# A change to a kernel

A Trainium2 kernel in Tile for eight cores. Each change is traced through the code before it is run; then its result is given, and at the end why.

## The inputs

From the reference program:

~~~python
kernel_name = 'mk_recurrent_d1_jaxref_r8_2b962f'
~~~

The reference program's inputs, by name, type and shape, before any split over the cores:

~~~text
L0_attn_x: bfloat16 [16, 256, 128]
L0_attn_wq: bfloat16 [32, 4, 4]
L0_attn_wk: bfloat16 [32, 4, 4]
L0_attn_wv: bfloat16 [32, 4, 4]
L0_attn_wi: bfloat16 [4, 384]
L0_attn_bi: bfloat16 [4]
L0_attn_wf: bfloat16 [4, 384]
L0_attn_bf: bfloat16 [4]
L0_attn_ln_w: bfloat16 [128]
L0_ffn_router_w: bfloat16 [128, 8]
L0_ffn_router_b: bfloat16 [8]
L0_ffn_w1: bfloat16 [8, 128, 1024]
L0_ffn_b1: bfloat16 [8, 1024]
L0_ffn_w2: bfloat16 [8, 512, 128]
L0_ffn_b2: bfloat16 [8, 128]
~~~

## The kernel

This version passes the check below. Lines that stand in the diff are not repeated here, as marked.

~~~python
import concourse.bass as bass
import concourse.tile as tile
from concourse import mybir
BF = mybir.dt.bfloat16
F32 = mybir.dt.float32
F16 = mybir.dt.float16
ALU = mybir.AluOpType
ACTF = mybir.ActivationFunctionType
AX = mybir.AxisListType
def input_shard_spec():
    return {"L0_attn_x": (("core_a", "core_b", "hbm"), None, None)}
def kernel(tc, ins, outs):
# ... lines 13 to 339 stand in the diff
                zb = z_ps[:, 2 * b:2 * b + 2, :]
                tz = wp.tile([128, 2, 128], F32, name=f"tz{b}")
                nc.scalar.activation(tz[:], zb, ACTF.Tanh, scale=0.25)
                w = wp.tile([128, 2, 128], F32, name=f"w{b}")
                V.tensor_tensor(out=w[:], in0=zb, in1=s2[b][:], op=ALU.mult)
                u = wp.tile([128, 2, 128], F32, name=f"u{b}")
                V.scalar_tensor_tensor(out=u[:], in0=tz[:], scalar=1.0, in1=w[:], op0=ALU.add, op1=ALU.mult)
                ol = wp.tile([128, 2, 128], BF, name=f"ol{b}")
                V.tensor_tensor(out=ol[:], in0=u[:], in1=x_sb[:, 2 * b:2 * b + 2, :], op=ALU.add)
                cc.remote_dma_broadcast_einops(every[b][:], ol[:].rearrange("p t d -> p (t d)"), remote_sem=cc.sems[b], repeat="R p f -> S p R f")
            for b in range(2):
                cc.wait_inc(cc.sems[b], 16, acquire=[every[b][:]])
        nc.sync.dma_start(out=out_d[:, :, 0, :], in_=every[0][:])
        nc.scalar.dma_start(out=out_d[:, :, 1, :], in_=every[1][:])
~~~

## The check

Each version is built for the chip and then run in the instruction-level simulator with its race detector on. The run must end, and the outputs must be finite and agree with the reference within bounds. A version can fail by a data race, a semaphore race, a deadlock, NaN or inf, wrong values, a read of memory that it has not written, or a refusal by the build. The simulator fills memory that was never written with NaN and refuses most reads of bytes that still belong to an earlier tile. Tile gives a tile its slot at its first write; tiles of one tag take their slots in the order in which the code first writes them, while other ready work may be reordered; a deadlock over slots is found when the kernel is built.

## Change 1, to the kernel above

~~~diff
--- before.py
+++ after.py
@@ -13,327 +13,422 @@
     nc = tc.nc
     x_d = ins["L0_attn_x"].rearrange("b (p j) d -> p b (j d)", j=2)
     w1_d = ins["L0_ffn_w1"].rearrange("e d f -> d e f")
-    w2_d = ins["L0_ffn_w2"].rearrange("e (p c) d -> p e (c d)", c=4)
+    w2_d = ins["L0_ffn_w2"].rearrange("e (c p) d -> p e c d", c=4)
     out_d = outs[0].rearrange("(r b) (p j) d -> p r b (j d)", b=2, j=2)
+    PE, ACT, POOL, V = nc.tensor, nc.scalar, nc.gpsimd, nc.vector
     with (
         tc.sbuf_pool(name="const", bufs=1) as cp,
         tc.sbuf_pool(name="work", bufs=1) as wp,
         tc.sbuf_pool(name="rot", bufs=3) as rp,
         tc.psum_pool(name="psum", bufs=1) as pp,
     ):
-        bufs = dict(e=3, y=1, z=1, m=1, s=1, h=1)
+        bufs = dict(e=3, a=2, y=1, z=1, h=1)
         def ps(tag, shape, dt=F32):
             return pp.tile(shape, dt, name="ps_" + tag, tag=tag, bufs=bufs[tag])
-        x_sb = wp.tile([128, 4, 128], BF, name="x_sb")
+        def ct_(shape, dt, name):
+            return cp.tile(shape, dt, name=name)
+        def wt_(shape, dt, name):
+            return wp.tile(shape, dt, name=name)
+        def iota(t, pattern, base, cm):
+            POOL.iota(t, pattern=pattern, base=base, channel_multiplier=cm, allow_small_or_imprecise_dtypes=True)
+        def vcmp(out, in0, s, op):
+            V.tensor_scalar(out=out, in0=in0, scalar1=s, scalar2=None, op0=op)
+        def mm(out, lhsT, rhs, start=True, stop=True, **kw):
+            PE.matmul(out, lhsT=lhsT, rhs=rhs, start=start, stop=stop, **kw)
+        def acc(out, lhsT, rhs):
+            PE.matmul(out, lhsT=lhsT, rhs=rhs, start=False, stop=True, skip_group_check=True)
+        ms = tc.manual_schedule()
+        ms.__enter__()
+        ACT.preload_act_table_set("natural_log_exp_and_others")
+        x_sb = wt_([128, 4, 128], BF, "x_sb")
         nc.sync.dma_start(out=x_sb[:].rearrange("p (b j) d -> p b (j d)", j=2), in_=x_d)
-        rw = cp.tile([128, 8], BF, name="rw")
-        nc.scalar.dma_start(out=rw[:], in_=ins["L0_ffn_router_w"][:, :])
-        rb = cp.tile([128, 8], BF, name="rb")
+        rw = ct_([128, 8], BF, "rw")
+        nc.sync.dma_start(out=rw[:], in_=ins["L0_ffn_router_w"][:, :])
+        rb = ct_([128, 8], BF, "rb")
         nc.sync.dma_start(out=rb[:], in_=ins["L0_ffn_router_b"][:].unsqueeze(0).broadcast_to([128, 8]))
-        wqkv = cp.tile([128, 3, 4], BF, name="wqkv")
+        wqkv = ct_([128, 3, 4], BF, "wqkv")
         for i, k in enumerate(("L0_attn_wq", "L0_attn_wk", "L0_attn_wv")):
-            (nc.scalar if i < 2 else nc.sync).dma_start(out=wqkv[:, i, :], in_=ins[k].rearrange("h o i -> (h o) i"))
-        nc.scalar.preload_act_table_set("natural_log_exp_and_others")
-        b1p = cp.tile([128, 1024], BF, name="b1p")
-        wg = cp.tile([128, 385], BF, name="wg")
-        b2p = cp.tile([128, 128], BF, name="b2p")
-        nc.vector.memset(wg[:], 0.0)
-        nc.vector.memset(b1p[:], 0.0)
-        nc.vector.memset(b2p[:], 0.0)
-        def iota(t, pattern, base, cm):
-            nc.gpsimd.iota(t, pattern=pattern, base=base, channel_multiplier=cm, allow_small_or_imprecise_dtypes=True)
-        d0 = cp.tile([128, 128], F32, name="d0")
+            nc.sync.dma_start(out=wqkv[:, i, :], in_=ins[k].rearrange("h o i -> (h o) i"))
+        wg = ct_([128, 385], BF, "wg")
+        b1p = ct_([128, 128], BF, "b1p")
+        b2z = ct_([128, 4, 128], BF, "b2z")
+        w1 = ct_([128, 8, 1024], BF, "w1")
+        w2 = ct_([128, 8, 4, 128], BF, "w2")
+        lnw = ct_([128, 128], BF, "lnw")
+        onesm = ct_([128, 128], BF, "onesm")
+        V.memset(onesm[:], 1.0 / 128)
+        V.memset(wg[:], 0.0)
+        epst = ct_([128, 1], F32, "epst")
+        V.memset(epst[:], 1e-5)
+        V.memset(b1p[:], 0.0)
+        d0 = ct_([128, 128], F32, "d0")
         iota(d0[:], [[1, 128]], 0, -1)
         for i, k in enumerate(("i", "f")):
-            nc.gpsimd.dma_start(out=wg[4 * i:4 * i + 4, 0:384], in_=ins["L0_attn_w" + k][:, :])
-            nc.gpsimd.dma_start(out=wg[4 * i:4 * i + 4, 384:385], in_=ins["L0_attn_b" + k][:].unsqueeze(1))
-        d4 = cp.tile([128, 128], F32, name="d4")
+            POOL.dma_start(out=wg[4 * i:4 * i + 4, 0:384], in_=ins["L0_attn_w" + k][:, :])
+        for i, k in enumerate(("i", "f")):
+            POOL.dma_start(out=wg[4 * i:4 * i + 4, 384:385], in_=ins["L0_attn_b" + k][:].unsqueeze(1))
+        rev = ct_([128, 4, 8], F32, "rev")
+        iota(rev[:], [[0, 4], [-1, 8]], 8, 0)
+        d4 = ct_([128, 128], F32, "d4")
         iota(d4[:].rearrange("p (a b) -> p a b", b=4), [[4, 32], [0, 4]], 0, -1)
-        d32 = cp.tile([128, 128], F32, name="d32")
+        d32 = ct_([128, 128], F32, "d32")
         iota(d32[:].rearrange("p (a b) -> p a b", b=32), [[32, 4], [0, 32]], 0, -1)
-        rev = cp.tile([128, 4, 8], F32, name="rev")
-        iota(rev[:], [[0, 4], [-1, 8]], 8, 0)
-        ecol = cp.tile([128, 4, 8], BF, name="ecol")
+        ecol = ct_([128, 4, 8], BF, "ecol")
         iota(ecol[:], [[0, 4], [1, 8]], 0, 0)
-        iota_s = cp.tile([128, 1024], F16, name="iota_s")
+        iota_s = ct_([128, 1024], F16, "iota_s")
         iota(iota_s[:], [[1, 1024]], 0, 0)
-        iota_p = cp.tile([128, 8], F32, name="iota_p")
+        iota_p = ct_([128, 8], F32, "iota_p")
         iota(iota_p[:], [[128, 8]], 0, 1)
-        w1 = cp.tile([128, 8, 1024], BF, name="w1")
-        w2 = cp.tile([128, 8, 512], BF, name="w2")
         nc.sync.dma_start(out=w1[:, 0:2, :], in_=w1_d[:, 0:2, :])
-        nc.sync.dma_start(out=b1p[0:8, :], in_=ins["L0_ffn_b1"][:, :])
-        nc.sync.dma_start(out=w2[:, 0:2, :], in_=w2_d[:, 0:2, :])
-        nc.sync.dma_start(out=b2p[0:8, :], in_=ins["L0_ffn_b2"][:, :])
-        for i in range(1, 4):
+        nc.sync.dma_start(out=b1p[0:64, :], in_=ins["L0_ffn_b1"].rearrange("e (r p) -> (e r) p", p=128))
+        nc.sync.dma_start(out=w2[:, 0:2, :, :], in_=w2_d[:, 0:2, :, :])
+        nc.sync.dma_start(out=w1[:, 2:4, :], in_=w1_d[:, 2:4, :])
+        V.memset(b2z[:], 0.0)
+        for t in range(4):
+            nc.sync.dma_start(out=b2z[8 * t:8 * t + 8, t, :], in_=ins["L0_ffn_b2"][:, :])
+        nc.sync.dma_start(out=w2[:, 2:4, :, :], in_=w2_d[:, 2:4, :, :])
+        for i in range(2, 4):
             nc.sync.dma_start(out=w1[:, 2 * i:2 * i + 2, :], in_=w1_d[:, 2 * i:2 * i + 2, :])
-            nc.sync.dma_start(out=w2[:, 2 * i:2 * i + 2, :], in_=w2_d[:, 2 * i:2 * i + 2, :])
-        lnw = cp.tile([128, 128], BF, name="lnw")
+            nc.sync.dma_start(out=w2[:, 2 * i:2 * i + 2, :, :], in_=w2_d[:, 2 * i:2 * i + 2, :, :])
         nc.sync.dma_start(out=lnw[:], in_=ins["L0_attn_ln_w"][:].unsqueeze(0).broadcast_to([128, 128]))
-        V = nc.vector
-        epst = cp.tile([128, 1], F32, name="epst")
-        V.memset(epst[:], 1e-5)
-        onesm = cp.tile([128, 128], BF, name="onesm")
-        V.memset(onesm[:], 1.0 / 128)
-        ones = cp.tile([128, 128], BF, name="ones")
+        ident = ct_([128, 128], BF, "ident")
+        vcmp(ident[:], d0[:], 0.0, ALU.is_equal)
+        upper = ct_([128, 128], BF, "upper")
+        vcmp(upper[:], d0[:], 0.0, ALU.is_gt)
+        ones = ct_([128, 128], BF, "ones")
         V.memset(ones[:], 1.0)
-        zeros = cp.tile([128, 128], BF, name="zeros")
-        V.memset(zeros[:], 0.0)
-        pw = cp.tile([128, 8], F32, name="pw")
-        V.memset(pw[:], -0.5)
-        ohp = wp.tile([128, 7, 8], BF, name="ohp")
+        ohp = wt_([128, 7, 8], BF, "ohp")
         V.memset(ohp[:, 0:3, :], 0.0)
-        wgt = cp.tile([128, 2, 132], BF, name="wgt")
+        wgt = ct_([128, 2, 132], BF, "wgt")
         V.memset(wgt[:], 0.0)
-        va = wp.tile([128, 4, 4, 33], BF, name="va")
-        V.memset(va[:, :, :, 32:33], 1.0)
-        cts = []
-        for i in range(4):
-            ct = wp.tile([128, 2, 256], BF, name=f"ct{i}")
-            V.memset(ct[:, 1, 0:128], 0.0)
-            cts.append(ct)
-        def vcmp(out, in0, s, op):
-            V.tensor_scalar(out=out, in0=in0, scalar1=s, scalar2=None, op0=op)
-        ident = cp.tile([128, 128], BF, name="ident")
-        vcmp(ident[:], d0[:], 0.0, ALU.is_equal)
-        upper = cp.tile([128, 128], BF, name="upper")
-        vcmp(upper[:], d0[:], 0.0, ALU.is_gt)
-        identf = cp.tile([128, 8], F32, name="identf")
-        vcmp(identf[:], d0[:, 0:8], 0.0, ALU.is_equal)
-        ident16 = cp.tile([128, 128], F16, name="ident16")
-        vcmp(ident16[:], d0[:], 0.0, ALU.is_equal)
-        id2 = cp.tile([128, 8], BF, name="id2")
-        V.tensor_scalar(out=id2[:], in0=d0[:, 0:8], scalar1=0.0, scalar2=2.0, op0=ALU.is_equal, op1=ALU.mult)
-        bd = cp.tile([128, 128], BF, name="bd")
+        cm_ps = ps("y", [128, 8])
+        mm(cm_ps[:], onesm[:], rw[:])
+        xT_ps = ps("e", [128, 512], BF)
+        for t in range(4):
+            PE.transpose(xT_ps[:, 128 * t:128 * t + 128], x_sb[:, t, :], ident[:])
+        xT = wt_([128, 512], BF, "xT")
+        ACT.copy(xT[:], xT_ps[:])
+        st = wt_([128, 4, 6], F32, "st")
+        mv = wt_([128, 4, 2], F32, "mv")
+        rwc = ct_([128, 8], F32, "rwc")
+        rwh = ct_([128, 2, 8], BF, "rwh")
+        V.bn_stats(out=st[:, 0, :], in_=x_sb[:, 0, :])
+        V.bn_stats(out=st[:, 1, :], in_=x_sb[:, 1, :])
+        V.tensor_tensor(out=rwc[:], in0=rw[:], in1=cm_ps[:], op=ALU.subtract)
+        V.bn_stats(out=st[:, 2, :], in_=x_sb[:, 2, :])
+        V.tensor_copy(out=rwh[:, 0, :], in_=rwc[:])
+        V.bn_stats(out=st[:, 3, :], in_=x_sb[:, 3, :])
+        for t in range(3):
+            V.bn_aggr(out=mv[:, t, :], in_=st[:, t, :])
+        V.tensor_tensor(out=rwh[:, 1, :], in0=rwc[:], in1=rwh[:, 0, :], op=ALU.subtract)
+        V.bn_aggr(out=mv[:, 3, :], in_=st[:, 3, :])
+        lnv = wt_([128, 4], F32, "lnv")
+        ACT.activation(lnv[:].unsqueeze(2), mv[:, :, 1:2], ACTF.Ln, bias=epst[:])
+        sd = wt_([128, 4], F32, "sd")
+        ACT.activation(sd[:], lnv[:], ACTF.Exp, scale=0.5)
+        rstd = wt_([128, 4], F32, "rstd")
+        ACT.activation(rstd[:], lnv[:], ACTF.Exp, scale=-0.5)
+        lg_ps = ps("y", [128, 4, 8])
+        for t in range(4):
+            for hl in range(2):
+                mm(lg_ps[:, t, :], xT[:, 128 * t:128 * t + 128], rwh[:, hl, :], start=(hl == 0), stop=(hl == 1))
+        bd = ct_([128, 128], BF, "bd")
         vcmp(bd[:], d4[:], 0.0, ALU.is_le)
+        xn = wt_([128, 4, 128], BF, "xn")
+        def norm_v(t):
+            V.tensor_scalar(out=xn[:, t, :], in0=x_sb[:, t, :], scalar1=mv[:, t, 0:1], scalar2=rstd[:, t:t + 1], op0=ALU.subtract, op1=ALU.mult)
+        nmr = wt_([128, 4], F32, "nmr")
+        def norm_a(t):
+            ACT.activation(xn[:, t, :], x_sb[:, t, :], ACTF.Identity, scale=rstd[:, t:t + 1], bias=nmr[:, t:t + 1])
+        lg = wt_([128, 4, 8], F32, "lg")
+        V.tensor_tensor(out=lg[:], in0=rb[:].unsqueeze(1).broadcast_to([128, 4, 8]), in1=sd[:].unsqueeze(2).broadcast_to([128, 4, 8]), op=ALU.mult)
+        V.scalar_tensor_tensor(out=nmr[:].unsqueeze(2), in0=mv[:, :, 0:1], scalar=-1.0, in1=rstd[:].unsqueeze(2), op0=ALU.mult, op1=ALU.mult)
+        norm_a(2)
+        norm_a(3)
+        V.tensor_tensor(out=lg[:], in0=lg[:], in1=lg_ps[:], op=ALU.add)
+        norm_v(0)
+        mx = wt_([128, 4], F32, "mx")
+        V.tensor_reduce(out=mx[:], in_=lg[:], axis=AX.X, op=ALU.max)
+        norm_v(1)
+        ge = wt_([128, 4, 8], F32, "ge")
+        V.tensor_tensor(out=ge[:], in0=lg[:], in1=mx[:].unsqueeze(2).broadcast_to([128, 4, 8]), op=ALU.is_ge)
         V.scalar_tensor_tensor(out=bd[:], in0=d4[:], scalar=-3.0, in1=bd[:], op0=ALU.is_ge, op1=ALU.mult)
-        pc = cp.tile([128, 128], BF, name="pc")
-        vcmp(pc[:], d32[:], 0.0, ALU.is_le)
-        V.scalar_tensor_tensor(out=pc[:], in0=d32[:], scalar=-31.0, in1=pc[:], op0=ALU.is_ge, op1=ALU.mult)
-        V.scalar_tensor_tensor(out=pc[:], in0=pc[:], scalar=-1.0 / 32, in1=ident[:], op0=ALU.mult, op1=ALU.add)
-        cm_ps = ps("y", [128, 8])
-        nc.tensor.matmul(cm_ps[:], lhsT=onesm[:], rhs=rw[:], start=True, stop=True)
-        rwc = cp.tile([128, 8], F32, name="rwc")
-        V.tensor_tensor(out=rwc[:], in0=rw[:], in1=cm_ps[:], op=ALU.subtract)
-        rwh = cp.tile([128, 2, 8], BF, name="rwh")
-        V.tensor_copy(out=rwh[:, 0, :], in_=rwc[:])
-        V.tensor_tensor(out=rwh[:, 1, :], in0=rwc[:], in1=rwh[:, 0, :], op=ALU.subtract)
-        xT_ps = ps("e", [128, 512], BF)
-        for t in range(4):
-            nc.tensor.transpose(xT_ps[:, 128 * t:128 * t + 128], x_sb[:, t, :], ident[:])
-        xT = wp.tile([128, 512], BF, name="xT")
-        nc.scalar.copy(xT[:], xT_ps[:])
-        st = wp.tile([128, 4, 6], F32, name="st")
-        mv = wp.tile([128, 4, 2], F32, name="mv")
-        for t in range(4):
-            V.bn_stats(out=st[:, t, :], in_=x_sb[:, t, :])
-        for t in range(4):
-            V.bn_aggr(out=mv[:, t, :], in_=st[:, t, :])
-        lnv = wp.tile([128, 4], F32, name="lnv")
-        nc.scalar.activation(lnv[:].unsqueeze(2), mv[:, :, 1:2], ACTF.Ln, bias=epst[:])
-        sd = wp.tile([128, 4], F32, name="sd")
-        nc.scalar.activation(sd[:], lnv[:], ACTF.Exp, scale=0.5)
-        rstd = wp.tile([128, 4], F32, name="rstd")
-        nc.scalar.activation(rstd[:], lnv[:], ACTF.Exp, scale=-0.5)
-        lg_ps = ps("y", [128, 4, 8])
-        for t in range(4):
-            for hl in range(2):
-                nc.tensor.matmul(lg_ps[:, t, :], lhsT=xT[:, 128 * t:128 * t + 128], rhs=rwh[:, hl, :], start=(hl == 0), stop=(hl == 1))
-        lg = wp.tile([128, 4, 8], F32, name="lg")
-        V.tensor_tensor(out=lg[:], in0=rb[:].unsqueeze(1).broadcast_to([128, 4, 8]), in1=sd[:].unsqueeze(2).broadcast_to([128, 4, 8]), op=ALU.mult)
-        V.tensor_tensor(out=lg[:], in0=lg[:], in1=lg_ps[:], op=ALU.add)
-        mx = wp.tile([128, 4], F32, name="mx")
-        V.tensor_reduce(out=mx[:], in_=lg[:], axis=AX.X, op=ALU.max)
-        ge = wp.tile([128, 4, 8], F32, name="ge")
-        V.tensor_tensor(out=ge[:], in0=lg[:], in1=mx[:].unsqueeze(2).broadcast_to([128, 4, 8]), op=ALU.is_ge)
         V.tensor_tensor(out=ge[:], in0=ge[:], in1=rev[:], op=ALU.mult)
-        mx2 = wp.tile([128, 4], F32, name="mx2")
-        V.tensor_reduce(out=mx2[:], in_=ge[:], axis=AX.X, op=ALU.max)
-        oh = ohp[:, 3:7, :]
-        V.tensor_tensor(out=oh, in0=rev[:], in1=mx2[:].unsqueeze(2).broadcast_to([128, 4, 8]), op=ALU.is_equal)
-        xn = wp.tile([128, 4, 128], BF, name="xn")
-        for t in range(4):
-            nc.gpsimd.tensor_scalar(out=xn[:, t, :], in0=x_sb[:, t, :], scalar1=mv[:, t, 0:1], scalar2=rstd[:, t:t + 1], op0=ALU.subtract, op1=ALU.mult)
-        rk_ps = ps("y", [128, 4, 8])
-        nc.tensor.matmul(rk_ps[:], lhsT=ones[:], rhs=ecol[:], start=True, stop=False)
-        nc.tensor.matmul(rk_ps[:], lhsT=upper[:], rhs=oh, start=False, stop=False)
-        for i in range(3):
-            nc.tensor.matmul(rk_ps[:], lhsT=ones[:], rhs=ohp[:, i:i + 4, :], start=False, stop=(i == 2))
-        pv = wp.tile([128, 4, 8], F32, name="pv")
-        V.tensor_tensor(out=pv[:], in0=rk_ps[:], in1=oh, op=ALU.mult)
-        pos = wp.tile([128, 4], F32, name="pos")
-        V.tensor_reduce(out=pos[:], in_=pv[:], axis=AX.X, op=ALU.add)
-        pm = [wp.tile([128, 1024], BF, name=f"pm{t}") for t in range(4)]
-        xg = [wp.tile([128, 512], BF, name=f"xg{hf}") for hf in range(2)]
-        for hf in range(2):
-            hs = slice(512 * hf, 512 * hf + 512)
-            for t in range(4):
-                vcmp(pm[t][:, hs], iota_s[:, hs], pos[:, t:t + 1], ALU.is_equal)
-            g_ps = ps("e", [128, 512])
-            for t in range(4):
-                nc.tensor.matmul(g_ps[:], lhsT=xn[:, t, :], rhs=pm[t][:, hs], start=(t == 0), stop=(t == 3))
-            V.tensor_copy(out=xg[hf][:, 0:256], in_=g_ps[:, 0:256])
-            nc.scalar.copy(xg[hf][:, 256:512], g_ps[:, 256:512])
-        wbd = cp.tile([128, 3, 128], BF, name="wbd")
-        for i in range(3):
+        wbd = ct_([128, 3, 128], BF, "wbd")
+        def mk_wbd(i):
             V.tensor_tensor(
                 out=wbd[:, i, :].rearrange("p (h i) -> p h i", i=4),
                 in0=wqkv[:, i:i + 1, :].broadcast_to([128, 32, 4]), in1=bd[:].rearrange("p (h i) -> p h i", i=4), op=ALU.mult)
-        at_ps = ps("m", [128, 2, 128])
-        nc.tensor.matmul(at_ps[:, 0, :], lhsT=wbd[:, 1, :], rhs=wbd[:, 0, :], start=True, stop=True)
-        nc.tensor.matmul(at_ps[:, 1, :], lhsT=wbd[:, 2, :], rhs=pc[:], start=True, stop=True)
-        at_sb = cp.tile([128, 2, 128], BF, name="at_sb")
-        nc.scalar.mul(at_sb[:, 0, :], at_ps[:, 0, :], 32.0 ** -0.5)
-        nc.scalar.copy(at_sb[:, 1, :], at_ps[:, 1, :])
-        wgt_ps = ps("h", [128, 8])
+        mk_wbd(0)
+        mx2 = wt_([128, 4], F32, "mx2")
+        V.tensor_reduce(out=mx2[:], in_=ge[:], axis=AX.X, op=ALU.max)
+        mk_wbd(1)
+        oh = ohp[:, 3:7, :]
+        V.tensor_tensor(out=oh, in0=rev[:], in1=mx2[:].unsqueeze(2).broadcast_to([128, 4, 8]), op=ALU.is_equal)
+        mk_wbd(2)
+        pc = ct_([128, 128], BF, "pc")
+        vcmp(pc[:], d32[:], 0.0, ALU.is_le)
+        wgt_ps = ps("h", [128, 10])
         for i in range(3):
-            nc.tensor.matmul(wgt_ps[:], lhsT=wg[:, 128 * i:128 * i + 128], rhs=ident[:, 0:8], start=(i == 0), stop=(i == 2))
-        nc.scalar.copy(wgt[:, :, 4:8], wgt_ps[:].rearrange("p (g h) -> p g h", g=2))
-        gsel = cp.tile([128, 2, 32, 4], BF, name="gsel")
+            mm(wgt_ps[:, 0:8], wg[:, 128 * i:128 * i + 128], ident[:, 0:8], start=(i == 0), stop=(i == 2))
+        gsel = ct_([128, 2, 32, 4], BF, "gsel")
         for g in range(2):
-            V.tensor_copy(out=gsel[:, g, :, :], in_=ident[:, 4 * g:4 * g + 4].unsqueeze(1).broadcast_to([128, 32, 4]))
-        gb_ps = ps("h", [128, 2])
+            POOL.tensor_copy(out=gsel[:, g, :, :], in_=ident[:, 4 * g:4 * g + 4].unsqueeze(1).broadcast_to([128, 32, 4]))
         for g in range(2):
-            nc.tensor.matmul(gb_ps[:, g:g + 1], lhsT=gsel[:, g, :, :].rearrange("p a b -> p (a b)"), rhs=wg[:, 384:385], start=True, stop=True)
-        gb = cp.tile([128, 2], F32, name="gb")
-        nc.scalar.copy(gb[:], gb_ps[:])
-        gam = cp.tile([128, 128], F32, name="gam")
-        nc.gpsimd.tensor_scalar(out=gam[:], in0=lnw[:], scalar1=1.0, scalar2=0.25, op0=ALU.add, op1=ALU.mult)
-        xnT_ps = ps("s", [128, 512], BF)
-        for t in range(4):
-            nc.tensor.transpose(xnT_ps[:, 128 * t:128 * t + 128], xn[:, t, :], ident[:])
-        xnT = wp.tile([128, 512], BF, name="xnT")
-        nc.scalar.copy(xnT[:].rearrange("d (b p j) -> d b j p", b=2, j=2), xnT_ps[:].rearrange("d (b j p) -> d b j p", b=2, j=2))
-        g_ps = ps("h", [128, 2, 256])
+            mm(wgt_ps[:, 8 + g:9 + g], gsel[:, g, :, :].rearrange("p a b -> p (a b)"), wg[:, 384:385])
+        ACT.copy(wgt[:, :, 4:8], wgt_ps[:, 0:8].rearrange("p (g h) -> p g h", g=2))
+        gb = ct_([128, 2], F32, "gb")
+        ACT.copy(gb[:], wgt_ps[:, 8:10])
+        xnT_ps = ps("a", [128, 512], BF)
+        for t in (2, 3, 0, 1):
+            PE.transpose(xnT_ps[:, 128 * t:128 * t + 128], xn[:, t, :], ident[:])
+        xnT = wt_([128, 512], BF, "xnT")
+        ACT.copy(xnT[:].rearrange("d (b p j) -> d b j p", b=2, j=2), xnT_ps[:].rearrange("d (b j p) -> d b j p", b=2, j=2))
+        rk_ps = ps("y", [128, 4, 8])
+        mm(rk_ps[:], ones[:], ecol[:], start=True, stop=False)
+        mm(rk_ps[:], upper[:], oh, start=False, stop=False)
+        for i in range(3):
+            mm(rk_ps[:], ones[:], ohp[:, i:i + 4, :], start=False, stop=(i == 2))
+        pv = wt_([128, 4, 8], F32, "pv")
+        pos = wt_([128, 4], F32, "pos")
+        for t in range(4):
+            V.scalar_tensor_tensor(out=pv[:, t, :], in0=rk_ps[:, t, :], scalar=0.0, in1=oh[:, t, :], op0=ALU.add, op1=ALU.mult, accum_out=pos[:, t:t + 1])
+        pm = [wt_([128, 1024], BF, f"pm{t}") for t in range(4)]
+        def onehot(t, hf):
+            hs = slice(512 * hf, 512 * hf + 512)
+            vcmp(pm[t][:, hs], iota_s[:, hs], pos[:, t:t + 1], ALU.is_equal)
+        onehot(0, 0)
+        onehot(1, 0)
+        V.scalar_tensor_tensor(out=pc[:], in0=d32[:], scalar=-31.0, in1=pc[:], op0=ALU.is_ge, op1=ALU.mult)
+        onehot(2, 0)
+        V.scalar_tensor_tensor(out=pc[:], in0=pc[:], scalar=-1.0 / 32, in1=ident[:], op0=ALU.mult, op1=ALU.add)
+        onehot(3, 0)
+        pos16 = wt_([128, 4], F16, "pos16")
+        V.tensor_copy(out=pos16[:], in_=pos[:])
+        gt_ps = ps("e", [128, 2, 256])
         for g in (1, 0):
             for b in range(2):
-                nc.tensor.matmul(g_ps[:, g, :], lhsT=wgt[:, g, 4 - 4 * b:132 - 4 * b], rhs=xnT[:, 256 * b:256 * b + 256], start=(b == 0), stop=(b == 1))
-        y_ps = ps("m", [128, 512])
-        nc.tensor.matmul(y_ps[:], lhsT=at_sb[:, 0, :], rhs=xnT[:], start=True, stop=True)
-        yk = wp.tile([128, 512], BF, name="yk")
-        nc.scalar.copy(yk[:], y_ps[:])
-        v_ps = ps("s", [128, 4, 4, 32])
-        for t in range(4):
-            nc.tensor.matmul(v_ps[:, t, :, :], lhsT=xnT[:, 128 * t:128 * t + 128], rhs=at_sb[:, 1, :], start=True, stop=True)
-        V.tensor_copy(out=va[:, :, :, 0:32], in_=v_ps[:])
-        lf = wp.tile([128, 256], F32, name="lf")
-        nc.scalar.activation(lf[:], g_ps[:, 1, :], ACTF.Abs, bias=gb[:, 1:2])
-        nc.scalar.activation(lf[:], lf[:], ACTF.Exp, scale=-1.0)
-        nc.scalar.activation(lf[:], lf[:], ACTF.Ln, bias=1.0)
-        nc.scalar.preload_act_table_set("exp_and_others")
-        mf = wp.tile([128, 256], F32, name="mf")
-        V.tensor_scalar(out=mf[:], in0=g_ps[:, 1, :], scalar1=gb[:, 1:2], scalar2=0.0, op0=ALU.add, op1=ALU.min)
-        igb = wp.tile([128, 256], F32, name="igb")
-        V.tensor_scalar(out=igb[:], in0=g_ps[:, 0, :], scalar1=gb[:, 0:1], scalar2=None, op0=ALU.add)
-        cs = wp.tile([128, 256], F32, name="cs")
+                mm(gt_ps[:, g, :], wgt[:, g, 4 - 4 * b:132 - 4 * b], xnT[:, 256 * b:256 * b + 256], start=(b == 0), stop=(b == 1))
+        at_ps = ps("h", [128, 2, 128])
+        mm(at_ps[:, 0, :], wbd[:, 1, :], wbd[:, 0, :])
+        lf = wt_([128, 256], F32, "lf")
+        ACT.activation(lf[:], gt_ps[:, 1, :], ACTF.Abs, bias=gb[:, 1:2])
+        ACT.activation(lf[:], lf[:], ACTF.Exp, scale=-1.0)
+        ACT.activation(lf[:], lf[:], ACTF.Ln, bias=1.0)
+        ACT.preload_act_table_set("exp_and_others")
+        xg = [wt_([128, 512], BF, f"xg{hf}") for hf in range(2)]
+        xg_ps = [None, None]
+        def gather(hf):
+            xg_ps[hf] = ps("e", [128, 512])
+            for t in range(4):
+                mm(xg_ps[hf][:], xn[:, t, :], pm[t][:, 512 * hf:512 * hf + 512], start=(t == 0), stop=(t == 3))
+        gather(0)
+        mm(at_ps[:, 1, :], wbd[:, 2, :], pc[:])
+        ACT.copy(xg[0][:, 0:256], xg_ps[0][:, 0:256])
+        at_sb = ct_([128, 2, 128], BF, "at_sb")
+        ACT.mul(at_sb[:, 0, :], at_ps[:, 0, :], 32.0 ** -0.5)
+        ACT.copy(at_sb[:, 1, :], at_ps[:, 1, :])
+        mf = wt_([128, 256], F32, "mf")
+        V.tensor_scalar(out=mf[:], in0=gt_ps[:, 1, :], scalar1=gb[:, 1:2], scalar2=0.0, op0=ALU.add, op1=ALU.min)
+        V.tensor_copy(out=xg[0][:, 256:512], in_=xg_ps[0][:, 256:512])
+        cs = wt_([128, 256], F32, "cs")
         V.tensor_tensor_scan(out=cs[:], data0=mf[:], data1=lf[:], initial=0.0, op0=ALU.add, op1=ALU.subtract)
-        an = wp.tile([128, 2, 256], F32, name="an")
+        an = wt_([128, 2, 256], F32, "an")
+        igb = wt_([128, 256], F32, "igb")
+        V.tensor_scalar(out=igb[:], in0=gt_ps[:, 0, :], scalar1=gb[:, 0:1], scalar2=None, op0=ALU.add)
         V.tensor_tensor(out=an[:, 0, :], in0=cs[:], in1=igb[:], op=ALU.subtract)
-        nm = wp.tile([128, 256], BF, name="nm")
+        nm = wt_([128, 256], BF, "nm")
         V.tensor_tensor_scan(out=nm[:], data0=an[:, 0, :], data1=an[:, 0, :], initial=3e38, op0=ALU.min, op1=ALU.min)
-        V.tensor_tensor(out=an[:, 1, :], in0=nm[:], in1=cs[:], op=ALU.subtract)
+        ident16 = ct_([128, 128], F16, "ident16")
+        POOL.tensor_copy(out=ident16[:], in_=ident[:])
+        va = wt_([128, 4, 4, 33], BF, "va")
+        POOL.memset(va[:, :, :, 32:33], 1.0)
+        cts = []
+        for i in range(2):
+            c = wt_([128, 2, 512], BF, f"ct{i}")
+            POOL.memset(c[:, :, 0:128], 0.0)
+            cts.append(c)
+        pw = ct_([128, 8], F32, "pw")
+        POOL.memset(pw[:], -0.5)
+        gam = ct_([128, 128], F32, "gam")
+        POOL.tensor_scalar(out=gam[:], in0=lnw[:], scalar1=1.0, scalar2=0.25, op0=ALU.add, op1=ALU.mult)
+        identf = ct_([128, 8], F32, "identf")
+        V.tensor_copy(out=identf[:], in_=ident[:, 0:8])
+        ag, acts, ysb, pts = {}, {}, {}, {}
+        z_ps = ps("z", [128, 4, 128])
+        def hidden(e, g):
+            h_ps = ps("e", [128, 4, 128])
+            r = 8 * e + 4 * g
+            mm(h_ps[:], b1p[:], ident[:, r:r + 4].unsqueeze(2).broadcast_to([128, 4, 128]))
+            xe = xg[e // 4][:, 128 * (e % 4):128 * (e % 4) + 128]
+            for c in range(4):
+                acc(h_ps[:, c, :], w1[:, e, 512 * g + 128 * c:512 * g + 128 * c + 128], xe)
+            ag[e, g] = h_ps
+        def glu(e):
+            th = rp.tile([128, 4, 128], F32, name="th")
+            ACT.activation(th[:], ag[e, 1][:], ACTF.Tanh, scale=0.5)
+            ac = rp.tile([128, 4, 128], BF, name="ac")
+            V.scalar_tensor_tensor(out=ac[:], in0=th[:], scalar=1.0, in1=ag[e, 0][:], op0=ALU.add, op1=ALU.mult)
+            acts[e] = ac
+        def mask(e):
+            p_e = rp.tile([128, 512], BF, name="p_e")
+            vcmp(p_e[:], pb[:], iota_p[:, e:e + 1], ALU.is_equal)
+            pts[e] = p_e
+        def project(e):
+            y_ps = ym[:, 0:128]
+            for c in range(4):
+                mm(y_ps, acts[e][:, c, :], w2[:, e, c, :], start=(c == 0), stop=(c == 3))
+            y_sb = rp.tile([128, 128], BF, name="y_sb")
+            ACT.copy(y_sb[:], y_ps)
+            ysb[e] = y_sb
+        def scatter(e):
+            for t in range(4):
+                acc(z_ps[:, t, :], pts[e][:, 128 * t:128 * t + 128], ysb[e][:])
+        s2, hacc, sbank = [None, None], [None, None], {}
+        def scores(b, hp):
+            s0, s1 = ps("a", [128, 2, 256]), ps("a", [128, 512])
+            o = 256 * b
+            m_v = [s1[:, 256:512], ym[:, 128:384]]
+            for hh in range(2):
+                r = 4 * b + 2 * hp + hh
+                mm(m_v[hh], ident[:, r:r + 1].broadcast_to([128, 128]), nm[:])
+            for hh in range(2):
+                h = 2 * hp + hh
+                hs = slice(32 * h, 32 * h + 32)
+                mm(s0[:, hh, :], yk[hs, o:o + 128], xnT[hs, o:o + 256])
+                mm(s1[:, 128 * hh:128 * hh + 128], yk[hs, o + 128:o + 256], xnT[hs, o + 128:o + 256])
+            sbank[b, hp] = s0, s1, m_v
+        def decay(b, hp):
+            s0, s1, m_v = sbank[b, hp]
+            d0_ = rp.tile([128, 2, 256], F32, name="dm0")
+            d1_ = rp.tile([128, 2, 128], F32, name="dm1")
+            for hh in range(2):
+                bh = 4 * b + 2 * hp + hh
+                ACT.activation(d0_[:, hh, :], m_v[hh], ACTF.Exp, bias=aT[:, 0, bh:bh + 1])
+                ACT.activation(d1_[:, hh, :], m_v[hh][:, 128:256], ACTF.Exp, bias=aT[:, 1, bh:bh + 1])
+            ct = cts[(2 * b + hp) % 2]
+            V.scalar_tensor_tensor(out=ct[:, :, 256:512], in0=d0_[:], scalar=1e38, in1=s0[:], op0=ALU.min, op1=ALU.mult)
+            V.scalar_tensor_tensor(out=ct[:, :, 128:256], in0=d1_[:], scalar=1e38, in1=s1[:, 0:256].rearrange("p (h s) -> p h s", h=2), op0=ALU.min, op1=ALU.mult)
+            dg = ct[:, :, 128:384].rearrange("p h (k s) -> p h k s", k=2)
+            POOL.affine_select(out=dg, in_=dg, pattern=[[0, 2], [0, 2], [1, 128]], compare_op=ALU.is_ge, fill=0.0, base=0, channel_multiplier=-1)
+        def values(b, hp):
+            if hp == 0:
+                hacc[b] = ps("h", [128, 2, 4, 33])
+            for hh in range(2):
+                h = 2 * hp + hh
+                ct = cts[(2 * b + hp) % 2][:, hh, :]
+                for j in range(2):
+                    mm(hacc[b][:, j, h, :], ct[:, 256 + j:512:2], va[:, 2 * b, h, :], start=True, stop=False)
+                    mm(hacc[b][:, j, h, :], ct[:, j:256:2], va[:, 2 * b + 1, h, :], start=False, stop=True)
+        def normalise(b):
+            hsb = wt_([128, 2, 4, 33], F32, f"hsb{b}")
+            ACT.copy(hsb[:], hacc[b][:])
+            sq = wt_([128, 2, 4, 32], F32, f"sq{b}")
+            ACT.square(sq[:], hsb[:, :, :, 0:32])
+            n = wt_([128, 2, 4], F32, f"nn{b}")
+            n1 = n[:].unsqueeze(3)
+            V.scalar_tensor_tensor(out=n1, in0=hsb[:, :, :, 32:33], scalar=-1.0, in1=nmx[:, :, 4 * b:4 * b + 4].unsqueeze(3), op0=ALU.mult, op1=ALU.max)
+            V.tensor_tensor(out=n1, in0=n1, in1=hsb[:, :, :, 32:33], op=ALU.max)
+            V.tensor_scalar(out=n[:], in0=n[:], scalar1=1e-8, scalar2=1e-5 ** 0.5, op0=ALU.add, op1=ALU.mult)
+            vs = wt_([128, 2, 4], F32, f"vs{b}")
+            V.tensor_reduce(out=vs[:], in_=sq[:], axis=AX.X, op=ALU.add)
+            n2 = wt_([128, 2, 4], F32, f"n2{b}")
+            V.tensor_tensor(out=n2[:], in0=n[:], in1=n[:], op=ALU.mult)
+            V.scalar_tensor_tensor(out=n2[:], in0=vs[:], scalar=1.0 / 32, in1=n2[:], op0=ALU.mult, op1=ALU.add)
+            rs = wt_([128, 2, 4], F32, f"rs{b}")
+            POOL.tensor_tensor(out=rs[:].rearrange("p a b -> p (a b)"), in0=n2[:].rearrange("p a b -> p (a b)"), in1=pw[:], op=ALU.pow)
+            hn = wt_([128, 2, 4, 32], F32, f"hn{b}")
+            POOL.tensor_tensor(out=hn[:], in0=hsb[:, :, :, 0:32], in1=rs[:].unsqueeze(3).broadcast_to([128, 2, 4, 32]), op=ALU.mult)
+            s2b = wt_([128, 2, 128], F32, f"s2{b}")
+            POOL.tensor_tensor(out=s2b[:], in0=hn[:].rearrange("p a b c -> p a (b c)"), in1=gam[:].unsqueeze(1).broadcast_to([128, 2, 128]), op=ALU.mult)
+            s2[b] = s2b
+        y_ps = ps("a", [128, 512])
+        mm(y_ps[:], at_sb[:, 0, :], xnT[:])
+        yk = wt_([128, 512], BF, "yk")
+        ACT.copy(yk[:], y_ps[:])
+        v_ps = ps("a", [128, 4, 4, 32])
+        for t in range(4):
+            mm(v_ps[:, t, :, :], xnT[:, 128 * t:128 * t + 128], at_sb[:, 1, :])
+        pb_ps = ps("y", [128, 512])
+        for t in range(4):
+            mm(pb_ps[:, 128 * t:128 * t + 128], pos16[:, t:t + 1].broadcast_to([128, 128]), ident16[:])
+        hidden(0, 1)
+        hidden(0, 0)
+        ACT.copy(va[:, :, :, 0:32], v_ps[:])
         t_ps = ps("h", [128, 2, 2, 8])
         for j in range(2):
-            nc.tensor.matmul(t_ps[:, 0, j, :], lhsT=an[:, 0, 128 * j:128 * j + 128], rhs=identf[:], start=True, stop=True)
+            mm(t_ps[:, 0, j, :], an[:, 0, 128 * j:128 * j + 128], identf[:])
+        aT = wt_([128, 2, 8], F32, "aT")
+        V.tensor_scalar(out=aT[:], in0=t_ps[:, 0, :, :], scalar1=-1.0, scalar2=None, op0=ALU.mult)
+        V.tensor_tensor(out=an[:, 1, :], in0=nm[:], in1=cs[:], op=ALU.subtract)
+        glu(0)
+        pb = wt_([128, 512], F16, "pb")
+        ACT.copy(pb[:], pb_ps[:])
+        ohT_ps = ps("y", [32, 128], BF)
+        PE.transpose(ohT_ps[:], oh.rearrange("p t e -> p (t e)"), ident[:])
+        ohT = wt_([128, 128], BF, "ohT")
+        POOL.memset(ohT[:], 0.0)
+        ACT.mul(ohT[0:32, :], ohT_ps[:], 2.0)
+        ym = ps("y", [128, 512])
+        scores(0, 0)
+        decay(0, 0)
+        mask(0)
+        hidden(1, 1)
         for j in range(2):
-            nc.tensor.matmul(t_ps[:, 1, j, :], lhsT=an[:, 1, j:256:2], rhs=identf[:], start=True, stop=True)
-        aT = wp.tile([128, 2, 8], F32, name="aT")
-        V.tensor_scalar(out=aT[:], in0=t_ps[:, 0, :, :], scalar1=-1.0, scalar2=None, op0=ALU.mult)
-        nmx = wp.tile([128, 2, 8], F32, name="nmx")
-        nc.scalar.activation(nmx[:], t_ps[:, 1, :, :], ACTF.Exp)
-        pos16 = wp.tile([128, 4], F16, name="pos16")
-        V.tensor_copy(out=pos16[:], in_=pos[:])
-        pb_ps = ps("e", [128, 512])
-        for t in range(4):
-            nc.tensor.matmul(pb_ps[:, 128 * t:128 * t + 128], lhsT=pos16[:, t:t + 1].broadcast_to([128, 128]), rhs=ident16[:], start=True, stop=True)
-        pb = wp.tile([128, 512], F16, name="pb")
-        nc.scalar.copy(pb[:], pb_ps[:])
-        s2 = [None, None]
-        hacc = [None, None]
-        def attend(b, hp):
-            if hp == 0:
-                hacc[b] = ps("h", [128, 2, 4, 33])
-            h_ps = hacc[b]
-            m_ps = ps("m", [128, 2, 256])
-            for hh in range(2):
-                r = 4 * b + 2 * hp + hh
-                nc.tensor.matmul(m_ps[:, hh, :], lhsT=ident[:, r:r + 1].broadcast_to([128, 128]), rhs=nm[:], start=True, stop=True)
-            for hh in range(2):
-                h = 2 * hp + hh
-                bh = 4 * b + h
-                s_ps = ps("s", [128, 384])
-                hs = slice(32 * h, 32 * h + 32)
-                o = 256 * b
-                nc.tensor.matmul(s_ps[:, 0:256], lhsT=yk[hs, o:o + 128], rhs=xnT[hs, o:o + 256], start=True, stop=True)
-                nc.tensor.matmul(s_ps[:, 256:384], lhsT=yk[hs, o + 128:o + 256], rhs=xnT[hs, o + 128:o + 256], start=True, stop=True)
-                dm = rp.tile([128, 384], F32, name="dm")
-                nc.scalar.activation(dm[:, 0:256], m_ps[:, hh, :], ACTF.Exp, bias=aT[:, 0, bh:bh + 1])
-                nc.scalar.activation(dm[:, 256:384], m_ps[:, hh, 128:256], ACTF.Exp, bias=aT[:, 1, bh:bh + 1])
-                ct = cts[bh % 4]
-                V.scalar_tensor_tensor(out=ct[:, 0, :], in0=dm[:, 0:256], scalar=1e38, in1=s_ps[:, 0:256], op0=ALU.min, op1=ALU.mult)
-                V.scalar_tensor_tensor(out=ct[:, 1, 128:256], in0=dm[:, 256:384], scalar=1e38, in1=s_ps[:, 256:384], op0=ALU.min, op1=ALU.mult)
-                for k in range(2):
-                    dg = ct[:, k, 128 * k:128 * k + 128]
-                    nc.gpsimd.affine_select(out=dg, in_=dg, pattern=[[1, 128]], compare_op=ALU.is_ge, fill=0.0, base=0, channel_multiplier=-1)
-                for j in range(2):
-                    nc.tensor.matmul(h_ps[:, j, h, :], lhsT=ct[:, 0, j:256:2], rhs=va[:, 2 * b, h, :], start=True, stop=False)
-                    nc.tensor.matmul(h_ps[:, j, h, :], lhsT=ct[:, 1, j:256:2], rhs=va[:, 2 * b + 1, h, :], start=False, stop=True)
-        def normalise(b):
-            hsb = wp.tile([128, 2, 4, 33], F32, name=f"hsb{b}")
-            nc.scalar.copy(hsb[:], hacc[b][:])
-            sq = wp.tile([128, 2, 4, 32], F32, name=f"sq{b}")
-            nc.gpsimd.tensor_tensor(out=sq[:], in0=hsb[:, :, :, 0:32], in1=hsb[:, :, :, 0:32], op=ALU.mult)
-            vs = wp.tile([128, 2, 4], F32, name=f"vs{b}")
-            V.tensor_reduce(out=vs[:], in_=sq[:], axis=AX.X, op=ALU.add)
-            nn = wp.tile([128, 2, 4], F32, name=f"nn{b}")
-            V.scalar_tensor_tensor(out=nn[:].unsqueeze(3), in0=hsb[:, :, :, 32:33], scalar=-1.0, in1=nmx[:, :, 4 * b:4 * b + 4].unsqueeze(3), op0=ALU.mult, op1=ALU.max)
-            V.tensor_tensor(out=nn[:].unsqueeze(3), in0=nn[:].unsqueeze(3), in1=hsb[:, :, :, 32:33], op=ALU.max)
-            n1 = wp.tile([128, 2, 4], F32, name=f"n1{b}")
-            V.tensor_scalar(out=n1[:], in0=nn[:], scalar1=1e-8, scalar2=1e-5 ** 0.5, op0=ALU.add, op1=ALU.mult)
-            n2 = wp.tile([128, 2, 4], F32, name=f"n2{b}")
-            V.tensor_tensor(out=n2[:], in0=n1[:], in1=n1[:], op=ALU.mult)
-            vv = wp.tile([128, 2, 4], F32, name=f"vv{b}")
-            V.scalar_tensor_tensor(out=vv[:], in0=vs[:], scalar=1.0 / 32, in1=n2[:], op0=ALU.mult, op1=ALU.add)
-            rs = wp.tile([128, 2, 4], F32, name=f"rs{b}")
-            nc.gpsimd.tensor_tensor(out=rs[:].rearrange("p a b -> p (a b)"), in0=vv[:].rearrange("p a b -> p (a b)"), in1=pw[:], op=ALU.pow)
-            hn = wp.tile([128, 2, 4, 32], F32, name=f"hn{b}")
-            nc.gpsimd.tensor_tensor(out=hn[:], in0=hsb[:, :, :, 0:32], in1=rs[:].unsqueeze(3).broadcast_to([128, 2, 4, 32]), op=ALU.mult)
-            s2b = wp.tile([128, 2, 128], F32, name=f"s2{b}")
-            nc.gpsimd.tensor_tensor(out=s2b[:], in0=hn[:].rearrange("p a b c -> p a (b c)"), in1=gam[:].unsqueeze(1).broadcast_to([128, 2, 128]), op=ALU.mult)
-            s2[b] = s2b
-        z_ps = ps("z", [128, 4, 128])
-        nc.tensor.matmul(z_ps[:], lhsT=zeros[:], rhs=xnT[:], start=True, stop=True)
-        def expert(e):
-            p_e = rp.tile([128, 512], BF, name="p_e")
-            vcmp(p_e[:], pb[:], iota_p[:, e:e + 1], ALU.is_equal)
-            xe = xg[e // 4][:, 128 * (e % 4):128 * (e % 4) + 128]
-            w1v = w1[:, e, :].rearrange("d (g p c) -> d g c p", g=2, c=4)
-            b1v = b1p[:].rearrange("e (g p c) -> e g c p", g=2, c=4)
-            ag = []
-            for g in (1, 0):
-                h_ps = ps("e", [128, 4, 128])
-                for c in range(4):
-                    nc.tensor.matmul(h_ps[:, c, :], lhsT=w1v[:, g, c, :], rhs=xe, start=True, stop=False)
-                    nc.tensor.matmul(h_ps[:, c, :], lhsT=b1v[:, g, c, :], rhs=ident[:, e:e + 1].broadcast_to([128, 128]), start=False, stop=True)
-                ag.append(h_ps)
-            th = rp.tile([128, 4, 128], F32, name="th")
-            nc.scalar.activation(th[:], ag[0][:], ACTF.Tanh, scale=0.5)
-            ac = rp.tile([128, 4, 128], BF, name="ac")
-            V.scalar_tensor_tensor(out=ac[:], in0=th[:], scalar=1.0, in1=ag[1][:], op0=ALU.add, op1=ALU.mult)
-            y_ps = ps("y", [128, 128])
-            nc.tensor.matmul(y_ps[:], lhsT=id2[:, e:e + 1].broadcast_to([128, 128]), rhs=b2p[:], start=True, stop=False)
-            for c in range(4):
-                nc.tensor.matmul(y_ps[:], lhsT=ac[:, c, :], rhs=w2[:, e, 128 * c:128 * c + 128], start=False, stop=(c == 3))
-            y_sb = rp.tile([128, 128], BF, name="y_sb")
-            nc.scalar.copy(y_sb[:], y_ps[:])
-            for t in range(4):
-                nc.tensor.matmul(z_ps[:, t, :], lhsT=p_e[:, 128 * t:128 * t + 128], rhs=y_sb[:], start=False, stop=True, skip_group_check=True)
-        for e in range(8):
-            if e < 4:
-                attend(e // 2, e % 2)
-                if e % 2:
-                    normalise(e // 2)
-            expert(e)
+            mm(t_ps[:, 1, j, :], an[:, 1, j:256:2], identf[:])
+        nmx = wt_([128, 2, 8], F32, "nmx")
+        ACT.activation(nmx[:], t_ps[:, 1, :, :], ACTF.Exp)
+        hidden(1, 0)
+        glu(1)
+        mm(z_ps[:], ohT[:], b2z[:].rearrange("p t d -> p (t d)"))
+        project(0)
+        scores(0, 1)
+        decay(0, 1)
+        scatter(0)
+        for t in range(4):
+            onehot(t, 1)
+        mask(1)
+        values(0, 0)
+        gather(1)
+        ACT.copy(xg[1][:, 0:256], xg_ps[1][:, 0:256])
+        V.tensor_copy(out=xg[1][:, 256:512], in_=xg_ps[1][:, 256:512])
+        hidden(2, 1)
+        hidden(2, 0)
+        glu(2)
+        project(1)
+        scores(1, 0)
+        decay(1, 0)
+        scatter(1)
+        mask(2)
+        values(0, 1)
+        normalise(0)
+        hidden(3, 1)
+        hidden(3, 0)
+        glu(3)
+        project(2)
+        scores(1, 1)
+        decay(1, 1)
+        scatter(2)
+        mask(3)
+        values(1, 0)
+        hidden(4, 1)
+        hidden(4, 0)
+        glu(4)
+        project(3)
+        scatter(3)
+        mask(4)
+        values(1, 1)
+        normalise(1)
+        for e in range(5, 8):
+            hidden(e, 1)
+            hidden(e, 0)
+            glu(e)
+            project(e - 1)
+            scatter(e - 1)
+            mask(e)
+        project(7)
+        scatter(7)
+        ms.__exit__(None, None, None)
         every = [wp.tile([128, 8, 256], BF, name=f"every{b}") for b in range(2)]
         with tc.collective(replica_groups=[list(range(8))], shared_outs=[t[:] for t in every], sems=2) as cc:
             for b in range(2):
~~~

### Trace

1. Hunk walk.
 - w2 layout becomes `"e (c p) d -> p e c d"`; w1 is sliced contiguously; `b1p` becomes [128,128].
 - PSUM tags become `e=3, a=2, y=1, z=1, h=1`. All code up to the collective sits inside `tc.manual_schedule()`.
 - Loads move to the sync queue; constants are reordered; `b2z` and `ohT` replace `id2`/`b2p`/`zeros`.
 - `norm_a`/`norm_v` replace the GpSimd normalisation; `pos` comes from `accum_out`.
 - `gb` shares `wgt_ps`; `cts` shrinks from four tiles to two of [128,2,512].
 - `hidden`, `glu`, `mask`, `project`, `scatter` replace `expert`; `scores`, `decay`, `values` replace `attend`. In `scores` two heads share the banks `s0` and `s1`.

2. PSUM budget: 3+2+1+1+1 = 8 banks. The largest tile is 512 fp32 = 2048 bytes; `hacc` is 2·4·33·4 = 1056 bytes. It fits exactly.

3. Weight index change. Hidden unit f = 512g + 128c + p comes from `w1[:, e, 512 * g + 128 * c:...]`. `b1p` row 8e+4g+c, column p, holds b1[e, 128(4g+c)+p], the same f. For e=7, g=1, c=3 the row is 63, inside `b1p[0:64, :]`; rows 64–127 are zeroed. `w2[p,e,c,:]` is row 128c+p. In the w2 load the e stride (512·128) is four c strides (128·128), so those dims fold and the DMA has three. Consistent.

4. b2 path. `ohT` row 8t+e holds 2·oh for token tile t, and `b2z[8 * t:8 * t + 8, t, :]` holds b2 only in block t. The product is 2·b2 of the chosen expert, as `id2` gave before. `V.memset(b2z[:], 0.0)` precedes the four DMAs, and `POOL.memset(ohT[:], 0.0)` precedes the ACT write of rows 0–31. The matmul into `z_ps` with start precedes `scatter(0)`, so bits are set and scatters add.

5. Tag e, 3 slots: `xT_ps`, `gt_ps`, `xg_ps[0]`, h(0,1), h(0,0), h(1,1), h(1,0), `xg_ps[1]`, h(2,1).
 - h(0,0) needs `xg_ps[0]` freed; its two copies stand earlier.
 - h(1,0) and `xg_ps[1]` need the pair of expert 0 freed; `glu(0)` stands earlier.
 - h(2,1) and h(2,0) need expert 1's pair freed; `glu(1)` stands earlier.
 - In the last trip, h(7,*) follows `glu(6)`. No cycle.

6. Tag a: `xnT_ps`, `y_ps`, `v_ps`, then two per `scores`. `ACT.copy(va...)` precedes `scores(0, 0)`; `decay(0, 0)` precedes `scores(0, 1)`. Tag h: `wgt_ps`, `at_ps`, `t_ps`, `hacc[0]`, `hacc[1]`; `nmx` is read before `values(0, 0)`, and `normalise(0)` copies before `values(1, 0)`. Tag y: `pb` is copied before `ohT_ps`, and `ACT.mul(ohT...)` stands before `ym`'s first write. Every release depends on earlier code, so in-order issue does not lock.

7. Could `project` lose accumulation because `ym` also holds `m_v[1]`? Its four matmuls are consecutive, and `m_v[1]` is a single start matmul written outside that group. Clearing bits leaves data. In `hidden` nothing else starts in that bank between bias and adds. In `values`, each start/stop pair is adjacent. Closed.

8. `ct` layout: columns 0:128 zero, 128:256 the block-1 diagonal, 256:384 the block-0 diagonal, 384:512 off-diagonal. `dg` masks 128:384 with col ≥ row in both halves. `values` reads `256+j:512:2` and `j:256:2`, 128 columns each, with the zero half under queries 0–127. `cts[hp]` is rewritten in `decay(1, 0)` after `values(0, 0)` and in `decay(1, 1)` after `values(0, 1)`. Correct.

9. `norm_a`: Identity(x·rstd − mean·rstd), with `nmr` written before the calls. `pos` by `accum_out` over (rk+0)·oh gives the rank if the accumulator adds; the printed lines do not state its operation, so this stays a small doubt. `bd` is finished before `mk_wbd(0)`, `pc` before `mm(at_ps[:, 1, :]...)`, `ident16` and `identf` before their matmuls, and `xg[1]` before `hidden(4, 1)`. `mask(e)` always precedes `scatter(e)`; rotation depth 3 covers the one-expert lag. GpSimd's new operands are all SBUF.

10. Now `scores(b, hp)` against the array. `hs = slice(32 * h, 32 * h + 32)` selects contraction partitions, so head h is row tile 32h. For hp=0:
 - hh=0, partitions 0–31: `s0[:, 0, :]` (256 columns), then `s1[:, 0:128]`;
 - hh=1, partitions 32–63: `s0[:, 1, :]`, then `s1[:, 128:256]`.
 For hp=1 the row tiles are 64 and 96. `s0` is one [128,2,256] fp32 tile, exactly one bank, and `s1` another.

11. What orders `s0[:, 0, :]` against `s0[:, 1, :]`, or `s1`'s two writes? They are four consecutive TensorE matmuls with no reader between; `decay` reads only after `scores` ends. Before the change, each head had its own `s_ps` from a one-slot tag, so head 1's write waited for Vector's reads of head 0; that wait goes with the removed block. The Trainium skill's PSUM page states that different row tiles may not access one bank at the same time, that software must synchronise them, and that two such TensorE writes of one tiling mode into one bank and quadrant raise a collision. Its TensorE page says row tiles run concurrently, starting about 4 ns apart. Queue order alone is not protection here.

12. Does the interleaving close it? `s1` of head 0 shares a row tile with `s0` of head 0 and queues behind it, so when `s0` of head 1 begins, head 0's stream has ended or is draining. For `s1`, head 1's 128 columns follow its own 256-column `s0`. That makes actual overlap short or absent, but it is timing, not a semaphore. Tile gives two TensorE instructions queue order only, which is enough except across row tiles. The conflict remains unordered in each of the four `scores` calls.

13. Weighing. Slots, indices, bits and initial writes close. What remains is the pair of row tiles writing a shared bank in `s0` and `s1`, present on every schedule, and the smaller doubt over `accum_out`. If the detector counts only actual overlap in time, the interleaving could let it through. The forecast is a PSUM bank conflict reported as a race, first in `scores(0, 0)`.

Verdict before the run: it fails with a data race (chance of passing: 42 in 100).

### Result

The version failed with a data race.

~~~text
concourse.bass_interp.WorkerRaceCondition: Worker process crashed during simulation: 1 (exit code 1), 2 (exit code 1), 3 (exit code 1), 4 (exit code 1), 5 (exit code 1), 6 (exit code 1), 7 (exit code 1), 8 (exit code 1)
Worker 1 raised bass_rust.PsumBankConflict: PSUM bank conflict (core 0): PE WRITE(ps_a_378) and the earlier PE WRITE(ps_a_378) both use PSUM bank 5, partitions 0-31, and nothing orders them: the earlier instruction is PE instruction #122 and engine PE is only synchronized with PE instructions through #116. PSUM collision: two Tensor Engine matmuls from different row tiles (stationary operands at SBUF partitions 0 and 32, tiling mode 32x128) write the same PSUM bank quadrant (partitions 0-127 and 0-127) without ordering. The PE array runs different row tiles of one tiling mode concurrently; on  [cut]
Prior Instruction I-382 :  PE Matmult out=[dt.float32@ps_a_378_set:[[512, 128], [1, 256]]] in=[dt.bfloat16@xnT_257_set:[[512, 32], [1, 256]], dt.bfloat16@yk_335_set:[[512, 32], [1, 128]]] start_tensor_calc=True stop_tensor_calc=True tile_size=(32, 128) tile_position=(0, 0) ldweights=False  layer=timed_kernel
Current Instruction I-384 :  PE Matmult out=[dt.float32@ps_a_378_set+256:[[512, 128], [1, 256]]] in=[dt.bfloat16@xnT_257_set+16384:[[512, 32], [1, 256]], dt.bfloat16@yk_335_set+16384:[[512, 32], [1, 128]]] start_tensor_calc=True stop_tensor_calc=True tile_size=(32, 128) tile_position=(32, 0) ldweights=False  layer=timed_kernel
Prior Instruction Traceback:
File "kernel.py", line 373, in kernel
scores(0, 0)
File "kernel.py", line 298, in scores
mm(s0[:, hh, :], yk[hs, o:o + 128], xnT[hs, o:o + 256])
File "kernel.py", line 37, in mm
PE.matmul(out, lhsT=lhsT, rhs=rhs, start=start, stop=stop, **kw)
Current Instruction Traceb
~~~

## Trying a fix

Step 11 found it. I-382 and I-384 are the `s0[:, hh, :]` matmuls of `scores(0, 0)`: row tiles 0 and 32, both in `ps_a_378`, bank 5. The same slip in `s1` is mended too. Each head needs its own bank for its 256 + 128 score columns.

~~~diff
--- before.py
+++ after.py
@@ -287,27 +287,30 @@
         s2, hacc, sbank = [None, None], [None, None], {}
         def scores(b, hp):
-            s0, s1 = ps("a", [128, 2, 256]), ps("a", [128, 512])
+            sc = [ps("a", [128, 512]), ps("a", [128, 512])]
             o = 256 * b
-            m_v = [s1[:, 256:512], ym[:, 128:384]]
+            m_v = [(ym[:, 128 + 128 * hh:256 + 128 * hh], sc[hh][:, 384:512]) for hh in range(2)]
             for hh in range(2):
                 r = 4 * b + 2 * hp + hh
-                mm(m_v[hh], ident[:, r:r + 1].broadcast_to([128, 128]), nm[:])
+                for k in range(2):
+                    mm(m_v[hh][k], ident[:, r:r + 1].broadcast_to([128, 128]), nm[:, 128 * k:128 * k + 128])
             for hh in range(2):
                 h = 2 * hp + hh
                 hs = slice(32 * h, 32 * h + 32)
-                mm(s0[:, hh, :], yk[hs, o:o + 128], xnT[hs, o:o + 256])
-                mm(s1[:, 128 * hh:128 * hh + 128], yk[hs, o + 128:o + 256], xnT[hs, o + 128:o + 256])
-            sbank[b, hp] = s0, s1, m_v
+                mm(sc[hh][:, 0:256], yk[hs, o:o + 128], xnT[hs, o:o + 256])
+                mm(sc[hh][:, 256:384], yk[hs, o + 128:o + 256], xnT[hs, o + 128:o + 256])
+            sbank[b, hp] = sc, m_v
         def decay(b, hp):
-            s0, s1, m_v = sbank[b, hp]
+            sc, m_v = sbank[b, hp]
             d0_ = rp.tile([128, 2, 256], F32, name="dm0")
             d1_ = rp.tile([128, 2, 128], F32, name="dm1")
             for hh in range(2):
                 bh = 4 * b + 2 * hp + hh
-                ACT.activation(d0_[:, hh, :], m_v[hh], ACTF.Exp, bias=aT[:, 0, bh:bh + 1])
-                ACT.activation(d1_[:, hh, :], m_v[hh][:, 128:256], ACTF.Exp, bias=aT[:, 1, bh:bh + 1])
+                for k in range(2):
+                    ACT.activation(d0_[:, hh, 128 * k:128 * k + 128], m_v[hh][k], ACTF.Exp, bias=aT[:, 0, bh:bh + 1])
+                ACT.activation(d1_[:, hh, :], m_v[hh][1], ACTF.Exp, bias=aT[:, 1, bh:bh + 1])
             ct = cts[(2 * b + hp) % 2]
-            V.scalar_tensor_tensor(out=ct[:, :, 256:512], in0=d0_[:], scalar=1e38, in1=s0[:], op0=ALU.min, op1=ALU.mult)
-            V.scalar_tensor_tensor(out=ct[:, :, 128:256], in0=d1_[:], scalar=1e38, in1=s1[:, 0:256].rearrange("p (h s) -> p h s", h=2), op0=ALU.min, op1=ALU.mult)
+            for hh in range(2):
+                V.scalar_tensor_tensor(out=ct[:, hh, 256:512], in0=d0_[:, hh, :], scalar=1e38, in1=sc[hh][:, 0:256], op0=ALU.min, op1=ALU.mult)
+                V.scalar_tensor_tensor(out=ct[:, hh, 128:256], in0=d1_[:, hh, :], scalar=1e38, in1=sc[hh][:, 256:384], op0=ALU.min, op1=ALU.mult)
             dg = ct[:, :, 128:384].rearrange("p h (k s) -> p h k s", k=2)
             POOL.affine_select(out=dg, in_=dg, pattern=[[0, 2], [0, 2], [1, 128]], compare_op=ALU.is_ge, fill=0.0, base=0, channel_multiplier=-1)
~~~

Each head's two score matmuls now share one row tile and one bank, and the next pair waits for the slot's readers. The masks fit: 128 columns beside each head's 384, and 256 columns of `ym` from 128. The budget stays eight banks. Full-height mask matmuls beside 32-row ones already stood in `s1`, and the message names no fault there. A second fault behind the stopped run, such as `accum_out` or the bounds, is the remaining risk. Chance of passing: 82 in 100.

The patched version passed the check.

The pass confirms that separate banks for a call's two heads end the conflict, with `sc[hh]` covering both score products. The patched version was not run on a chip. The patch cures the fault and adds no wait between the two heads' score matmuls. It gives up the two-head Vector products: `decay` issues four instead of two, six activations instead of four, and `scores` four mask matmuls instead of two.

## Why change 1 failed

The deciding rule is on the Trainium skill's PSUM page: matmuls from different row tiles of one tiling mode may not write one bank and quadrant at once, and software must order them, since queue order does not. Before the change each head took its own `s_ps` from a one-slot tag, so head 1's first write waited for Vector's reads of head 0.

That page measures `PSUM_COLLISION` or wrong sums when such writes meet. Here the intervening `s1` matmul of head 0 may keep them apart in time, so the harm on a chip is possible rather than shown.

The trace in hindsight. Steps 10 and 11 decided it. Step 5 holds: counting three slots, h(0,1) is the fourth tile and takes over from `xT_ps`, h(0,0) from `xg_ps[0]`, whose two copies stand earlier, h(1,1) from `gt_ps`, and h(1,0) and `xg_ps[1]` from the pair of expert 0. The doubt in step 13 about actual overlap is settled: the detector asks for ordering. The doubt over `accum_out` is settled for this check: the patched version keeps that line and its outputs agreed with the reference within bounds.

To carry over. When matmuls of one tiling mode whose contraction slices start at different 32-partition offsets are merged into one PSUM bank and write the same quadrant, check that something beyond queue order, such as a wait on another engine's read between them, orders them, or give each row tile its own bank.
